# A change to a kernel

A Trainium2 kernel in raw Bass. Each change is traced through the code before it is run; then its result is given, and at the end why.

## The inputs

From the reference program:

~~~python
kernel_name = 'mk_macaron_d1_jaxref_r8_ea4a94'
~~~

The reference program's inputs, by name, type and shape:

~~~text
L0_attn_x: float32 [4, 1024, 128]
L0_attn_w_down_q: float32 [64, 128]
L0_attn_w_down_kv: float32 [64, 128]
L0_attn_w_up_q: float32 [1024, 64]
L0_attn_w_up_k: float32 [1024, 64]
L0_attn_w_up_v: float32 [1024, 64]
L0_attn_w_out: float32 [128, 1024]
L0_attn_ln_scale: float32 [128]
L0_attn_ln_bias: float32 [128]
L0_ffn_Wg: float32 [8, 128, 128]
L0_ffn_Wu: float32 [8, 128, 128]
L0_ffn_Wd: float32 [8, 128, 128]
L0_ffn_Wr: float32 [128, 8]
L0_ffn_temperature: float32 [1]
~~~

## The kernel

This version passes the check below. Parts that the changes do not touch are left out, as marked.

~~~python
from contextlib import ExitStack
import numpy as np
import concourse.bass as bass
from concourse import mybir
F32 = mybir.dt.float32
F16 = mybir.dt.float16
ALU = mybir.AluOpType
ACT = mybir.ActivationFunctionType
AX = mybir.AxisListType
B, S, D = 4, 1024, 128
H, DH = 16, 64
E, I = 8, 128
P = 128
T = B * S
NT = T // P
NQ = T // 512
TB = S // P
PAIRS = H // 2
UNITS = B * PAIRS
GROUPS = UNITS // 2
HALF = H * DH // 2
EPS = 1e-5
ZONE_LOW = float(0.5 - np.log(4.0 / 3.0))
CENTER = float(1.0 / np.e)
Z_LOW = float(np.log(ZONE_LOW / (1.0 - ZONE_LOW)))
MAX_SCALE = 64.0
def rope_tables():
    inv_freq = 1.0 / 10000.0 ** (np.arange(0, DH, 2, dtype=np.float32) / DH)
    freqs = np.outer(np.arange(S, dtype=np.float32), inv_freq)
    cos = np.concatenate([np.cos(freqs), np.cos(freqs)], -1)[:, ::2]
    sin = np.concatenate([np.sin(freqs), np.sin(freqs)], -1)[:, ::2]
    return np.stack([np.tile(cos.T[:DH // 2], (4, 1)), np.tile(sin.T[:DH // 2], (4, 1))], 1).astype(np.float32)
def up_columns(wq, wk):
    four = np.stack([np.transpose(w)[:, i::2] for w in (wq, wk) for i in range(2)], 1)
    return np.concatenate([four, four], 0)
def build(nc, x, wg, wu, wd, wr, temp, wdq, wdkv, wup_in, wuv, wo, lns, lnb, rope, out):
    with ExitStack() as ctx:
        def sb(name, shape, dt=F32):
            return ctx.enter_context(nc.sbuf_tensor(name, shape, dt))
        def sem(name):
            return ctx.enter_context(nc.semaphore(name))
        ps = ctx.enter_context(nc.psum_tensor("ps", [P, 8, 512], F32))
        xg = sb("xg", [P, B + 2, TB, D])
        xs = xg[:, 1:B + 1].rearrange("p b t d -> p (b t) d")
        ident = sb("ident", [P, P])
        ident16 = sb("ident16", [P, P], F16)
        xt_hi = sb("xt_hi", [P, T], F16)
        xt_lo = sb("xt_lo", [P, T], F16)
        w_ffn = {n: (sb(n + "_hi", [P, E, P], F16), sb(n + "_lo", [P, E, P], F16)) for n in ("wg", "wu")}
        wd32 = sb("wd32", [P, E, P])
        wd_hi, wd_lo = sb("wd_hi", [P, E, P], F16), sb("wd_lo", [P, E, P], F16)
        wr_hi, wr_lo = sb("wr_hi", [P, E], F16), sb("wr_lo", [P, E], F16)
        rtemp = sb("rtemp", [P, 1])
        rev = sb("rev", [P, E])
        GT = (B + 2) * TB
        stat6 = sb("stat6", [P, GT, 6])
        m_dif = sb("mean_dif", [P, GT])
# ... lines 58 to 64 stand in the diff
        cv_all = sb("cv_all", [P, NT, CV], F16)
        wc_hi = sb("wc_hi", [P, PAIRS, D], F16)
        wc_lo = sb("wc_lo", [P, PAIRS, D], F16)
        wup = sb("wup", [P, 4, 2, HALF], F16)
        wdn = sb("w_down_twice", [P, 2, 2, DH])
        lnsb = sb("lnsb", [P, 2])
        cs = sb("cs", [P, 2, S])
        big = 30 * 1024 - 800
        area = sb("area", [P, big])
        area_at = [0]
        def carve(n, dt=F32):
            words = n if dt is F32 else n // 2
            a = area[:, area_at[0]:area_at[0] + words]
            area_at[0] += words
            assert area_at[0] <= big, area_at
            return a if dt is F32 else a.bitcast(dt)
        FFN_WORDS, RING = 9 * 1024, 4
        area_at[0] = FFN_WORDS
        st = {n: carve(E * P) for n in ("wg", "wu")}
        st_up = carve(4 * HALF).rearrange("p (w n) -> p w n", w=4)
        st_v = carve(PAIRS * DH)
        st_o = carve(PAIRS * D)
        st_r = carve(E)
        staging_end = area_at[0]
        s_x = [sem(f"x_loaded_{n}") for n in range(B)]
        s_w = [sem(n + "_loaded") for n in ("wr", "wg", "wu", "wd")]
        s_up, s_small, s_rope = sem("up_w_loaded"), sem("small_loaded"), sem("rope_loaded")
        s_id, s_idz, s_c0 = sem("ident_ready"), sem("ident_zeroed"), sem("consts_ready")
        s_hi, s_lo, s_wc = sem("w_hi_done"), sem("w_lo_done"), sem("wc_product")
        s_wch, s_wcr = sem("wc_hi_done"), sem("wc_read")
        s_uph, s_upl = sem("up_hi_done"), sem("up_lo_done")
        s_wdh, s_wdl = sem("wd_hi_done"), sem("wd_lo_done")
        s_rt = sem("rtemp_done")
        x_v = x.rearrange("(n p) d -> p n d", p=P)
        split = [(st_r, wr_hi[:], wr_lo[:])] + [(st[n], *(t[:].rearrange("p e i -> p (e i)") for t in w_ffn[n]))
                                                for n in ("wg", "wu")]
        def load_sync(sp):
            def load_x(c):
                sp.dma_start(xs[:, 8 * c:8 * c + 8, :], x_v[:, 8 * c:8 * c + 8, :]).then_inc(s_x[c], 16)
            load_x(0)
            sp.dma_start(st_r, wr).then_inc(s_w[0], 16)
            sp.dma_start(st["wg"].rearrange("p (e i) -> p e i", e=E), wg.rearrange("e d i -> d e i")).then_inc(s_w[1], 16)
# ... lines 107 to 140 left out
        def constants(v):
# ... lines 142 to 146 left out
            nc.vector.memset(xg[:, B + 1], 0.0).then_inc(s_c0, 1)
            nc.vector.memset(mm[:], 0.0).then_inc(s_mmz, 1)
        def latent_out_product(pe):
            for g in range(2):
                for hh in range(2):
                    rows = slice(64 * hh, 64 * hh + 64)
                    for j in range(4 * g, 4 * g + 4):
                        last = nc.tensor.matmul(ps[rows, 6 + g, D * (j % 4):D * (j % 4) + D], st_v[rows, DH * j:DH * j + DH],
                                                st_o[rows, D * j:D * j + D], start=True, stop=True)
                last.then_inc(s_wc, 1)
        def latent_out_high(act, g):
            act.wait_ge(s_wc, g + 1)
            nc.scalar.copy(wc_hi[:, 4 * g:4 * g + 4, :], ps[:, 6 + g, :].rearrange("p (j d) -> p j d", d=D)).then_inc(s_wch, 1)
        def latent_out_low(v, g):
            v.wait_ge(s_wch, g + 1)
            nc.vector.tensor_tensor(wc_lo[:, 4 * g:4 * g + 4, :], ps[:, 6 + g, :].rearrange("p (j d) -> p j d", d=D),
                                    wc_hi[:, 4 * g:4 * g + 4, :], ALU.subtract).then_inc(s_wcr, 1)
        def up_high(act, w):
            act.wait_ge(s_up, 16)
            nc.scalar.copy(wup[:, w, 0, :], st_up[:, w, :]).then_inc(s_uph, 1)
        def down_high(act, n):
            act.wait_ge(s_w[3], 16)
            nc.scalar.copy(wd_hi[:, 4 * n:4 * n + 4, :], wd32[:, 4 * n:4 * n + 4, :]).then_inc(s_wdh, 1)
        def down_low(pool, n):
            pool.wait_ge(s_wdh, n + 1)
            part = slice(4 * n, 4 * n + 4)
            nc.gpsimd.tensor_tensor(wd_lo[:, part, :], wd32[:, part, :], wd_hi[:, part, :], ALU.subtract).then_inc(s_wdl, 1)
        def up_low(pool, n):
            pool.wait_ge(s_uph, n + 1)
            nc.gpsimd.tensor_tensor(wup[:, n, 1, :], st_up[:, n, :], wup[:, n, 0, :], ALU.subtract).then_inc(s_upl, 1)
        def inverse_root(link, v_eps, minus_half, root, tmp, result):
            i32 = mybir.dt.int32
            link(lambda: nc.vector.tensor_scalar(root.bitcast(i32), v_eps.bitcast(i32), -0.5, float(0x5F3759DF), ALU.mult, ALU.add))
            link(lambda: nc.vector.tensor_scalar(minus_half, v_eps, -0.5, None, ALU.mult), 2)
            for n in range(3):
                link(lambda: nc.vector.tensor_tensor(tmp, minus_half, root, ALU.mult))
                link(lambda: nc.vector.tensor_tensor(tmp, tmp, root, ALU.mult))
                link(lambda n=n: nc.vector.scalar_tensor_tensor(result if n == 2 else root, tmp, 1.5, root, ALU.add, ALU.mult))
        def chain(v, s, base):
            at = [0]
            def link(make, back=1):
                done = base + (at[0] + 1 - back)
                if done > 0:
                    v.wait_ge(s, done)
                make().then_inc(s, 1)
                at[0] += 1
            return link, at
        def norm(v, g, groups, s_chain, base, s_done, home, twice=False):
# ... lines 195 to 201 stand in the diff
                at[0] += 1
                nc.vector.bn_stats(stat6[:, g * TB + n, :], xj).then_inc(s_chain, 1)
            made = []
            def do(make, back=1):
                made.append(lambda: link(make, back))
            do(lambda: nc.vector.tensor_reduce(ms, stat6[:, at_g, 1:5:3], AX.X, ALU.add))
            do(lambda: nc.vector.tensor_reduce(vs, stat6[:, at_g, 2:6:3], AX.X, ALU.add), 2)
            do(lambda: nc.vector.scalar_tensor_tensor(md, m_e, 2.0, ms, ALU.mult, ALU.subtract), 2)
            do(lambda: nc.vector.scalar_tensor_tensor(md_, m_e, 2.0, ms, ALU.mult, ALU.subtract), 3)
            do(lambda: nc.vector.tensor_scalar(m_, ms, 0.5, None, ALU.mult), 4)
            do(lambda: nc.vector.scalar_tensor_tensor(md, md_, 0.25, md, ALU.mult, ALU.mult), 2)
            do(lambda: nc.vector.scalar_tensor_tensor(var_, vs, 1.0 / D, md, ALU.mult, ALU.add))
            do(lambda: nc.vector.tensor_scalar(v_e, var_, EPS, None, ALU.add))
            inverse_root(do, v_e, m_h, rt, tm, rt)
            if twice:
                do(lambda: nc.vector.tensor_tensor(v_e, var_, rt, ALU.mult))
                do(lambda: nc.vector.tensor_tensor(v_e, v_e, rt, ALU.mult))
                do(lambda: nc.vector.tensor_scalar(v_e, v_e, EPS, None, ALU.add))
                inverse_root(do, v_e, m_h, rt2, tm, var_)
                do(lambda: nc.vector.tensor_tensor(both, var_, rt, ALU.mult))
                do(lambda: nc.vector.scalar_tensor_tensor(nmb, m_, -1.0, both, ALU.mult, ALU.mult))
            count = TB * groups + len(made)
            def last():
                assert at[0] == count, at
                v.wait_ge(s_chain, base + count)
                if twice:
                    nc.vector.tensor_scalar(plus1, rt, 1.0, None, ALU.add)
                nc.vector.scalar_tensor_tensor(nm, m_, -1.0, rt, ALU.mult, ALU.mult).then_inc(s_done, 1)
            return [lambda n=n: stats(n) for n in range(TB * groups)] + made + [last], base + count
        area_at[0] = 0
        qk = {n: carve(4 * S, F16).rearrange("p (u h n) -> p u h n", u=2, h=2) for n in ("Q1", "K1")}
        here, area_at[0] = area_at[0], big - (2 * 2 * S + TB * P)
        assert area_at[0] >= staging_end
        qk.update({n: carve(4 * S, F16).rearrange("p (u h n) -> p u h n", u=2, h=2) for n in ("Q2", "K2")})
        cx = carve(TB * P).rearrange("p (t n) -> p t n", t=TB)
        s_qz = sem("qk_zeroed")
        def clear(v, n):
            if n > 8:
                v.wait_ge(s_qz, 8)
                nc.vector.memset(qk["K2"][64:65, (n - 9) // 2, (n - 9) % 2, :], -MAX_SCALE).then_inc(s_qz, 1)
                return
            if n < 8:
# ... lines 244 to 263 left out
        mm = sb("max_columns", [P, 2, P])
# ... lines 265 to 272 left out
        def ffn(name, at):
# ... lines 274 to 285 left out
            def temporaries(p):
                bank, small = (5, ps[:, 4, 8 * GT:8 * GT + 3 * TB]) if first else (6, ps[:, 7, 256:256 + 3 * TB]) if p == 0 else (5, r678)
# ... lines 288 to 296 left out
            s_ch, s_rstd = sem(name + "_norm_chain"), sem(name + "_rstd")
# ... lines 298 to 301 left out
            s_wr, s_wt = sem(name + "_w_rows"), sem(name + "_w_rows_stored")
            s_wa = [sem(f"{name}_w_on_all_{n}") for n in range(RING)]
            s_wo = sem(name + "_w_rows_out")
            w_out = nc.dram_tensor(name + "_w_rows_in_dram", (B, E, S), F32).ap()
# ... lines 306 to 317 left out
            def in_fp32(i):
                return first or i >= 16 * B - 2 or i < 16 * (B - 1) and i % 16 in WHOLE
# ... lines 320 to 325 left out
            def turns(body):
                for t in range(B):
                    body(t, t == B - 1)
            def sync(sp):
                o_v = out.rearrange("(n p) d -> p n d", p=P)
                def weights_to_all(i, t, k):
                    if k == 0:
                        sp.wait_ge(s_wo, 16 * (t + 1))
                    if i < by_product:
                        return
                    if i >= RING:
                        sp.wait_ge(s_gw, i - (RING - 1))
                    row = w_out[t, k % E, 512 * (k // E):512 * (k // E) + 512].unsqueeze(0)
                    sp.dma_start(w_all[:, i % RING, :], row.broadcast_to([P, 512])).then_inc(s_wa[i % RING], 16)
                def rows_out(t):
                    sp.wait_ge(s_wt, t + 1)
                    sp.dma_start(w_out[t].rearrange("e (n q) -> (e n) q", q=P), w_rows[0:E * TB, t % 2, :]).then_inc(s_wo, 16)
                def write_out(n0, n1, added):
                    sp.wait_ge(s_y, added)
                    sp.dma_start(o_v[:, n0:n1, :], xs[:, n0:n1, :]).then_inc(s_out, 16)
                def turn(t, last):
                    for k in range(16):
                        weights_to_all(t * 16 + k, t, k)
                        if not last and k == (15 if first else 15):
                            rows_out(t + 1)
                        if not first and t > 0 and k == 8:
                            write_out(TB * (t - 1), TB * t, 2 * t + 1)
                def end():
                    if first:
                        sp.wait_ge(s_rope, 16)
                    else:
                        write_out(TB * (B - 1), TB * (B - 1) + 4, 2 * B)
                        write_out(TB * (B - 1) + 4, TB * B, 2 * B + 1)
                        sp.wait_ge(s_out, (B + 1) * 16)
                start = [lambda: load_sync(sp)] if first else []
                return start + [lambda: rows_out(0)], [lambda: turns(turn), end]
            def tensor(pe, early=()):
                def transpose(p, a):
                    pe.wait_ge(s_xn, 2 * p + (a + 1))
                    if a == 1 and not (first and p == 0):
                        pe.wait_ge(s_xlo, 2 * p + 1)
                    elif first and p > 0:
# ... lines 368 to 373 stand in the diff
                def router(p):
                    pe.wait_ge(s_xlo, 2 * p + 2)
                    if not first and p > 0:
                        pe.wait_ge(s_y, 2 * p - 1)
                    for j in range(TB):
                        cols = bass.ds(p * S + P * j, P)
                        for k, (a, b) in enumerate(((xt_hi, wr_hi), (xt_hi, wr_lo), (xt_lo, wr_hi))):
                            last = nc.tensor.matmul(ps[:, 7, E * j:E * j + E], a[:, cols], b[:],
                                                    start=(j == 0 and k == 0), stop=(k == 2), skip_group_check=True)
                    last.then_inc(s_z, 1)
                def weight_rows(p):
                    pe.wait_ge(s_routed, p + 1)
                    if first and p > 0:
                        pe.wait_ge(s_y, 2 * p)
                    nc.tensor.transpose(ps[0:E * TB, 6 if first or p == 0 else 5, 0:P], w_by_expert.rearrange("p e t -> p (e t)"), ident[:]).then_inc(s_wr, 1)
                def row_on_all(k):
                    if k == 0:
                        pe.wait_ge(s_wt, 1)
                    for j in range(4):
                        one = ident[0:E * TB, TB * k + j:TB * k + j + 1].broadcast_to([E * TB, P])
                        last = nc.tensor.matmul(ps[:, row_bank[k], P * j:P * j + P], one, w_rows[0:E * TB, 0, :],
                                                start=(j == 0), stop=True, skip_group_check=True)
                    last.then_inc(s_row, 1)
                def gate_up(i, t, k):
                    e, b = k % E, k % 2
                    cols = bass.ds(t * S + 512 * (k // E), 512)
                    for w_h, w_l, bank, read, done in ((g_hi, g_lo, b, s_si, s_g), (u_hi, u_lo, up_bank(i), s_hw, s_u)):
                        if bank < 2 or first:
                            if i >= 2:
                                pe.wait_ge(read, i - 1)
                        elif i >= 3 and in_fp32(i - 3):
                            pe.wait_ge(s_hw, i - 2)
                        elif i >= 3:
                            pe.wait_ge(s_hl, halves_up_to(i - 3))
                        elif i == 2:
                            pe.wait_ge(s_cx, 4 * B * PAIRS + 1)
                        o = ps[:, bank, :]
                        nc.tensor.matmul(o, w_h[:, e, :], xt_hi[:, cols], start=True, stop=False)
                        nc.tensor.matmul(o, w_h[:, e, :], xt_lo[:, cols], start=False, stop=False)
                        nc.tensor.matmul(o, w_l[:, e, :], xt_hi[:, cols], start=False, stop=True).then_inc(done, 1)
                def down(i, t, k, last_turn):
                    e, b = k % E, k % 2
                    if k == 0:
                        pe.wait_ge(s_wt, t + 1)
# ... lines 418 to 427 left out
                    for j in range(4):
                        o, tokens = ps[:, 6 + k // E, P * j:P * j + P], slice(P * j, P * j + P)
# ... lines 430 to 439 left out
                def turn(t, last):
                    for k in range(16):
# ... lines 442 to 460 left out
                        if not first and t < B - 2 and k == 15:
# ... lines 462 to 483 left out
                start = [lambda: transpose(0, 0), lambda: transpose(0, 1), lambda: router(0), lambda: weight_rows(0),
                         lambda: gate_up(0, 0, 0), lambda: gate_up(1, 0, 1), lambda: pe.wait_ge(s_wt, 1)]
                return start, [lambda: pe.sem_inc(s_dn, 2), lambda: turns(turn)]
            def scalar(act):
                def normed(p, a):
                    act.wait_ge(s_rstd, min(p + 1, 3) if first else 1 + p // 3)
# ... lines 490 to 511 left out
                def rows(p):
                    act.wait_ge(s_wr, p + 1)
                    nc.scalar.copy(w_rows[0:E * TB, p % 2, :], ps[0:E * TB, 6 if first or p == 0 else 5, 0:P]).then_inc(s_wt, 1)
# ... lines 515 to 519 left out
                def turn(t, last):
                    for k in range(16):
# ... lines 522 to 535 left out
                        if not last:
                            if first and k in (0, 1):
                                normed(t + 1, k)
                            if not first and t < B - 2 and k in (8, 8 + 1):
# ... lines 540 to 582 left out
            def vector(v):
# ... lines 584 to 595 left out
                def route(p):
# ... lines 597 to 603 left out
                    def do(make, back=1):
                        parts.append(lambda: link(make, back))
                    parts.append(lambda: v.wait_ge(s_ex, p + 1))
# ... lines 607 to 609 left out
                    parts.append(lambda: v.wait_ge(s_zr, p + 1))
# ... lines 611 to 616 left out
                    do(lambda: tr(r3, t0, AX.X, ALU.max), 2)
                    do(lambda: ts(r1, r0, 1e-8, None, ALU.is_lt), 2)
                    do(lambda: tt(oh, t0, wide(r3), ALU.is_equal), 2)
                    do(lambda: stt(fbm, oh, -4.0, fb_all, ALU.mult, ALU.add))
                    do(lambda: tr(r4, fbm, AX.X, ALU.max))
                    do(lambda: tt(fb, fb_all, wide(r1), ALU.mult), 2)
                    do(lambda: tt(t1, fbm, wide(r4), ALU.is_equal), 2)
                    do(lambda: tt(t1, t1, idx, ALU.mult))
                    do(lambda: tr(r5, t1, AX.X, ALU.max))
                    do(lambda: tt(t1, t1, wide(r5), ALU.is_equal))
                    do(lambda: tt(oh2, oh, t1, ALU.add))
                    do(lambda: tt(t0, fb, oh2, ALU.mult))
                    do(lambda: tt(w, w, t0, ALU.add))
                    do(lambda: tr(r6, w, AX.X, ALU.add))
                    do(lambda: ts(r6, r6, 1e-8, None, ALU.max))
                    do(lambda: nc.vector.reciprocal(r7, r6))
                    def normalized():
                        assert at[0] == ROUTE_LINKS, at
                        v.wait_ge(s_rc, p * ROUTE_LINKS + ROUTE_LINKS)
                        tt(w_by_expert.rearrange("p e t -> p t e"), w, wide(r7), ALU.mult).then_inc(s_routed, 1)
                    return parts + [normalized]
                def add_y(t, a):
                    v.wait_ge(s_dn, t * 16 + (10 if a == 0 else 2))
                    xq = xg[:, bass.ds(t + (1 - a), 1), 4 * a:4 * a + 4, :].rearrange("p b t d -> p (b t) d")
                    y_ = ps[:, 6 + a, :].rearrange("p (t d) -> p t d", d=D)
                    nc.vector.scalar_tensor_tensor(xq, y_, 0.5, xq, ALU.mult, ALU.add).then_inc(s_y, 1)
                norm_at = [0]
                def low_half(i):
                    v.wait_ge(s_hh, halves_up_to(i))
                    if i >= 1:
                        v.wait_ge(s_dn, i)
                    nc.vector.tensor_tensor(hw_lo[:, i % 3, :], ps[:, up_bank(i), :], hw_hi[:, i % 3, :], ALU.subtract).then_inc(s_hl, 1)
                def weighted_here(k):
                    v.wait_ge(s_si, k + 1)
                    v.wait_ge(s_row, k + 1)
                    nc.vector.tensor_tensor(gw[:, k, :], gate[:, k, :], ps[:, row_bank[k], :], ALU.mult).then_inc(s_gw, 1)
                def turn(t, last):
                    between, after_ = ({k: [] for k in range(16)} for _ in range(2))
                    after_[1 if first else 2].append((lambda: add_y(t, 1)) if t > 0 else (lambda: v.sem_inc(s_y, 1)))
                    after_[9 if first else 10].append(lambda: add_y(t, 0))
                    if not last:
                        between[3 if first else 1].append(lambda: lo(t + 1, 0))
                        between[5 if first else 3].append(lambda: lo(t + 1, 1))
# ... lines 660 to 667 stand in the diff
                                    if parts:
                                        after_[k].append(parts.pop(0))
                            assert not parts, len(parts)
                    if first and t >= 2:
                        parts, an_at[0] = norm(v, *((1, 2) if t == 2 else (3, 1)), s_an, an_at[0], s_ann, in_psum, True)
                        parts[0] = lambda stats=parts[0]: (v.wait_ge(s_y, 2 * t + 1), stats())
                        for k in range(1, 16):
                            mine, others = [parts.pop(0) for _ in range(min(4, len(parts)))], after_[k]
                            after_[k] = []
                            if k == 1:
                                after_[k].append(others.pop(0))
                            while mine or others:
                                for some in (others, mine):
                                    if some:
                                        after_[k].append(some.pop(0))
                        assert not parts
                    if first and last:
                        for k in range(13):
                            after_[2 + k].append(lambda k=k: clear(v, k))
                    for k in range(16):
                        i, b = t * 16 + k, k % 2
                        if i < by_product:
                            weighted_here(k)
                        for f in between[k]:
                            f()
                        if not first and i > 0 and not in_fp32(i - 1):
                            low_half(i - 1)
                        v.wait_ge(s_gw, i + 1)
                        v.wait_ge(s_u, i + 1)
                        if first:
                            v.wait_ge(s_dn, i + 1)
                        elif in_fp32(i) and i >= 1:
                            v.wait_ge(s_dn, i)
                        h = hw[:, i % HW, :] if in_fp32(i) else ps[:, up_bank(i), :]
                        nc.vector.tensor_tensor(h, gw[:, b, :], ps[:, up_bank(i), :], ALU.mult).then_inc(s_hw, 1)
                        for f in after_[k]:
                            f()
                def rest():
                    turns(turn)
                    add_y(B, 1)
                if not first:
                    parts, norm_at[0] = norm(v, 1, 3, s_ch, 0, s_rstd, ps[:, 6, 0:8 * GT].rearrange("p (c n) -> p c n", c=8))
                    return parts + [lambda: lo(0, 0), lambda: lo(0, 1), lambda: logits(0)] + route(0), [rest]
                def normed_here():
                    v.wait_ge(s_rstd, 1)
                    for n in range(4, TB):
                        at_n = slice(TB + n, TB + n + 1)
                        last = nc.vector.tensor_scalar(xn[:, 1, n - 4, :], xg[:, 1, n, :], rstd[:, at_n], nmr[:, at_n], ALU.mult, ALU.add)
                    last.then_inc(s_xnd, 1)
                def start():
                    constants(v)
                    v.wait_ge(s_x[0], 16)
                    parts, at_ = norm(v, 1, 1, s_ch, 0, s_rstd, in_psum)
# ... lines 721 to 725 left out
                    v.wait_ge(s_rt, 1)
                    lo(0, 0)
                    lo(0, 1)
                    logits(0)
                    v.wait_ge(s_x[1], 16)
                    v.wait_ge(s_c0, 13)
                    norm_parts, norm_at[0] = norm(v, 2, 1, s_ch, at_, s_rstd, in_psum)
                    route_parts = route(0)
                    for f in norm_parts[:TB]:
                        f()
                    for n, f in enumerate(route_parts):
                        f()
                        if n == WC_AT:
                            latent_out_low(v, 0)
                    latent_out_low(v, 1)
                    for f in norm_parts[TB:]:
                        f()
                    for c in (2, 3):
                        v.wait_ge(s_x[c], 16)
                return [start], [rest]
            return (sync, tensor, scalar, gpsimd, vector), (s_si, s_hw, s_y)
        s_out = sem("out_written")
        s_an, s_ann = sem("attention_norm_chain"), sem("attention_norms")
        an_at = [0]
        (first_sync, first_tensor, first_scalar, first_gpsimd, first_vector), (s_si1, s_hw1, s_y1) = ffn("f1", 0)
        s_yr, s_yn, s_yT = sem("y_residual"), sem("yn_done"), sem("yT_done")
        s_h32 = sem("h32_done")
        s_lat, s_lhi, s_llo = sem("latents_product"), sem("latents_hi"), sem("latents_lo")
        spare = p_lo.rearrange("p s n -> p (s n)").bitcast(F32)
        yn = spare[:, 0:1024].rearrange("p (s j d) -> p s j d", s=2, j=4)
        h32 = spare[:, 1024:2048].rearrange("p (s n) -> p s n", s=2)
        SUMS, CASTS, LOWS = {1: (6, 1), 7: (7, 0), 9: (7, 1), 15: (8, 0)}, {2: 6, 10: 7}, {3: (6, 0), 5: (6, 1), 11: (7, 0), 13: (7, 1)}
        CHUNKS = 4 * GROUPS
        STEPS = 16
        def tiles(kind, off, hd, *span):
            return [(kind, off, hd, i) for i in range(*span)]
        letters = {"a": tiles("A", 0, 1, 10, 16), "b": tiles("A", 1, 0, 16), "c": tiles("A", 1, 1, 10),
                   "r": [("R", n, 0, i) for n in (7, 8) for i in range(2)],
                   "T": tiles("OT", -1, 0, 2), "P": tiles("OP", -1, 0, 2), "m": tiles("M", 0, 1, 1), "n": tiles("M", 1, 0, 1)}
        of_letter = {c: list(tiles_) for c, tiles_ in letters.items()}
        pe_order = ("axapayq apxaqay xTpqym pTxqryb xybpq rpbxqy bxPbpyqbP xpbybq bxbybpq bxbypbq bxcybpq pxncqcy rxcypq pcrxyq cxcpqy xcpcqcy").split()
        dve_order = ("aaaL aSCaa TtLm Ttrb bL rbS bPbLbPC bb bbb LbbSb bCcbL ncc rc LcrS cc LCccc").split()
        plan = {s: [letters[c].pop(0) for c in step if c not in "xypq"] for s, step in enumerate(pe_order)}
        assert not any(letters.values())
        letters = {"r": [("R", n, 0, i) for n in range(7) for i in range(2)], "a": tiles("A", 0, 0, 16), "m": tiles("M", 0, 0, 1),
                   "b": tiles("A", 0, 1, 10)}
        pe_start = "rtrlrtrrrrrlrtrrrlttlaaaaaalaataaaaatrblbaarblabmbbbSbbb"
        dve_start = "NNlrrlrrNrrrrrrrlNlraaaalaaaaaaaaalrbbaalrbabmlbbbbbb"
        act_start = "nnfhxnfhncfcxcnnfchhfxnfxchxhncffhxxxh"
        pool_start = "ssossoososssoooossososoos"
        before = [letters[c].pop(0) for c in pe_start if c in letters]
        assert not any(letters.values())
        read_before = {item: n + 1 for n, item in enumerate(before)}
        after = [("OT", -1, 0, 0), ("OT", -1, 0, 1), ("OP", -1, 0, 0), ("OP", -1, 0, 1)]
        def items(s, left):
            u = UNITS - 1 - left
            return [i for i in plan[s] if (2 * u + i[1] < CHUNKS if i[0] == "R" else i[1] <= left)]
        def read_by(item, left):
            return [i for s in range(STEPS) for i in items(s, left)].index(item) + 1
        def buffer_of(c):
            return ((c // 4) % 2, 2)[(c // 2) % 2], slice(512 * (c % 2), 512 * (c % 2) + 512)
        def rotation_read(c):
            if c < 7:
                return read_before[("R", c, 0, 1)]
            u = (c - 7) // 2
            n = len(before) + sum(len(items(s, UNITS - 1 - v)) for v in range(u) for s in range(STEPS))
            return n + read_by(("R", c - 2 * u, 0, 1), UNITS - 1 - u)
        def run_units(prologue, unit):
            prologue()
            n = len(before)
            for u in range(UNITS):
                left = UNITS - 1 - u
                unit(u, u % 2, left, n, n % 2)
                n += sum(len(items(s, left)) for s in range(STEPS))
            return n
        (sync, tensor, scalar, gpsimd, vector), _ = ffn("f2", ra_at)
        LATE_PE, LATE_ACT = {7: 2, 8: 1, 14: 1}, {6: 2, 7: 1, 8: 1, 9: 1, 14: 1}
        EARLY_DVE = {s: 1 for s in range(4, 16)}
        LATE_DVE = {1: 4, 2: 14, 3: 2, 6: 1, 8: 1, 9: 4, 10: 6, 11: 4, 12: 2, 13: 4, 14: 7}
        with nc.Block() as block:
            @block.tensor
            def _(pe):
                late, second = tensor(pe)
                def misc(item, u, k, n, par, ot_read=None):
                    kind, off, hd, i = item
                    w, slot = u + off, (k + off) % 2
                    bank = ps[:, 6 + par, :]
                    if n >= 2:
                        pe.wait_ge(s_mr, n - 1)
                    if kind == "R":
                        c = 2 * u + off
                        kind_, half_ = (c // 2) % 2, c % 2
                        if c < 7:
                            pe.wait_ge(s_llo, 3 * half_ + kind_ + 1)
                        which = 2 * kind_ + i
                        j0, t0 = P * ((c // 4) % 4), S * (c // 16) + 512 * half_
# ... lines 822 to 847 left out
                def scores(u, k, s, kk):
# ... lines 849 to 852 left out
                    keys, qs = slice(P * kt, P * kt + P), slice(512 * qh, 512 * qh + 512)
# ... lines 854 to 896 left out
                def transposes_early():
                    pe.wait_ge(s_si1, 16 * B - 1)
                    transposes(0)
                def latents_early():
                    pe.wait_ge(s_hw1, 16 * B - 1)
                    pe.wait_ge(s_si1, 16 * B)
                    pe.wait_ge(s_ann, 2)
# ... lines 904 to 906 left out
                def prologue():
                    todo, qt, ql = list(before), 1, 1
                    pe.wait_ge(s_y1, 2 * B + 1)
                    pe.wait_ge(s_uph, 4)
                    pe.wait_ge(s_upl, 4)
                    for c in pe_start:
# ... lines 913 to 972 left out
            def _(v):
# ... lines 974 to 976 left out
                def misc(item, u, k, n, par):
# ... lines 978 to 985 left out
                            v.wait_ge(s_rc, 2 * (c - 1))
                        nc.vector.tensor_tensor(ra[:, c % 2, i, :], bank, cos, ALU.mult)
                        nc.vector.tensor_tensor(rb[:, c % 2, 1 - i, :], bank, sin, ALU.mult).then_inc(s_mr, 1)
                    elif kind == "A":
                        qt, kh = i // 2, i % 2
                        nc.vector.tensor_reduce(mx[:, hd, kh, qt:qt + 1], bank, AX.X, ALU.max).then_inc(s_mr, 1)
                        if i == 15:
                            v.wait_ge(s_mr, n + 1)
                            nc.vector.tensor_reduce(mm[:, hd, 0:8], mx[:, hd].rearrange("p k q -> p q k"), AX.X,
                                                    ALU.max).then_inc(s_mm, 1)
                    elif kind == "M":
                        if w > 0:
                            v.wait_ge(s_mrow, (w * 2 + hd) * 16)
                        nc.vector.tensor_scalar(mt[0:8, hd, :], bank[0:8, 0:P], 1.0 / MAX_SCALE, None, ALU.mult).then_inc(s_mr, 1)
                    elif kind == "OT":
                        c_ = slice(4 * i, 4 * i + 4)
                        nc.vector.tensor_copy(cxt_hi[:, c_, :], bank.rearrange("p (t n) -> p t n", t=4)).then_inc(s_oh, 1)
                    else:
                        grp = (u + (off + PAIRS)) // PAIRS
                        xo = xg[:, bass.ds(grp, 1), 4 * i:4 * i + 4, :].rearrange("p b t d -> p (b t) d")
                        nc.vector.tensor_tensor(xo, xo, bank.rearrange("p (t d) -> p t d", d=D), ALU.add).then_inc(s_mr, 1)
                def context_low(item, u, par):
                    i = item[3]
                    c_ = slice(4 * i, 4 * i + 4)
                    v.wait_ge(s_oh, u * 2 + (i + 1))
                    nc.vector.tensor_tensor(cxt_lo[:, c_, :], ps[:, 6 + par, :].rearrange("p (t n) -> p t n", t=4), cxt_hi[:, c_, :],
                                            ALU.subtract).then_inc(s_mr, 1)
                def low(g, s):
                    v.wait_ge(s_ea, (g + 1) // 2)
                    v.wait_ge(s_e16, g + 1)
                    nc.vector.tensor_tensor(p_lo[:, s % 4, 0:512], ps[:, 2, :], p_hi[:, s % 4, 0:512],
                                            ALU.subtract).then_inc(s_pd, 1)
                def latents_low(q):
                    cols = slice(512 * q, 512 * q + 512)
                    for k, dst in enumerate((cq_t, ckv_t)):
                        v.wait_ge(s_lhi, 3 * q + k + 1)
                        nc.vector.tensor_tensor(dst[64:128, cols], ps[64:128, 2 + 2 * k + q % 2, :], dst[64:128, cols],
                                                ALU.subtract).then_inc(s_llo, 1)
                    v.wait_ge(s_lhi, 3 * q + 3)
                    cvt = cv_all[:, 4 * q:4 * q + 4, :]
                    both = ps[:, 1, 0:256].rearrange("p (t r) -> p t r", r=DH)
                    nc.vector.tensor_tensor(cvt[:, :, DH + 1:CV], both, cvt[:, :, 0:DH], ALU.subtract).then_inc(s_llo, 1)
                def prologue():
# ... lines 1029 to 1035 stand in the diff
                            for part in norm_parts[:11]:
                                part()
                            del norm_parts[:11]
                        elif c == "l":
                            latents_low(ql)
                            ql += 1
                        else:
                            n = len(before) - len(todo)
                            misc(todo.pop(0), 0, 0, n, n % 2)
                    assert not todo and ql == NQ and not norm_parts
                def row_sums(u, grp):
                    o = ps[:, 4 + grp % 2, 0:4 * (DH + 1)].rearrange("p (t r) -> p t r", r=DH + 1)
                    v.wait_ge(s_pv, u * STEPS + (4 * grp + 4))
                    v.wait_ge(s_cx, u * 4 + (grp + 2))
                    nc.vector.reciprocal(rsum, o[:, :, DH]).then_inc(s_rs, 1)
                def context(u, grp):
                    hd, qh = grp // 2, grp % 2
                    o = ps[:, 4 + grp % 2, 0:4 * (DH + 1)].rearrange("p (t r) -> p t r", r=DH + 1)
                    v.wait_ge(s_rs, u * 4 + (grp + 1))
                    nc.vector.tensor_tensor(cx[:, 4 * qh:4 * qh + 4, DH * hd:DH * hd + DH], o[:, :, 0:DH],
                                            rsum.unsqueeze(2).broadcast_to([P, 4, DH]), ALU.mult).then_inc(s_cx, 1)
                def unit(u, k, left, n, par):
                    for s in range(STEPS):
                        todo = items(s, left)
                        grp = (u, s // 4 - 1) if s > 3 else (u - 1, 3)
                        for c in dve_order[s]:
                            if c == "L":
                                low(u * STEPS + (s + 1 - s % 2), s + 1 - s % 2)
                            elif c == "S":
                                if u > 0 or s > 3:
                                    row_sums(*grp)
                            elif c == "C":
                                if u > 0 or s > 3:
                                    context(*grp)
                            elif c == "t":
                                context_low(converted, u, 1 - par)
                            elif todo and todo[0] in of_letter.get(c, ()):
                                converted = todo.pop(0)
                                par = 1 if left == 0 and s > 1 else par
                                misc(converted, u, k, n, par)
                                n, par = n + 1, 1 - par
                        assert not todo
                        if left < 3:
# ... lines 1079 to 1095 left out
            def _(act):
# ... lines 1097 to 1122 left out
                def normed(q):
                    if q >= 2:
                        act.wait_ge(s_yT, q - 1)
                    if q % 2 == 0 and q != 2:
                        act.wait_ge(s_ann, max(1, q // 2))
# ... lines 1128 to 1143 left out
                def latents_high(q):
                    cols = slice(512 * q, 512 * q + 512)
# ... lines 1146 to 1151 left out
                def prologue():
                    act.wait_ge(s_small, 144)
                    done = dict.fromkeys("nxfhc", 0)
                    for c in act_start:
# ... lines 1156 to 1172 left out
            def _(pool):
# ... lines 1174 to 1193 left out
                def prologue():
                    done = dict.fromkeys("so", 0)
                    for c in pool_start:
# ... lines 1197 to 1254 left out
def kernel(L0_attn_x, L0_attn_w_down_q, L0_attn_w_down_kv, L0_attn_w_up_q, L0_attn_w_up_k, L0_attn_w_up_v, L0_attn_w_out,
# ... lines 1256 to 1266 left out
    for n in _INS:
        a = np.ascontiguousarray(given[n])
        arrays["in_" + n] = a
        args.append(nc.dram_tensor("in_" + n, a.shape, mybir.dt.from_np(a.dtype), kind="ExternalInput").ap())
    args.append(nc.dram_tensor("out_x", (T, D), F32, kind="ExternalOutput").ap())
    build(nc, *args)
    r = run_bass_kernel_spmd(nc, [arrays], core_ids=[0])
    return np.reshape(r.results[0]["out_x"], (B, S, D))
~~~

## The check

Each version is built for the chip and then run in the instruction-level simulator with its race detector on. The run must end, and the outputs must be finite and agree with the reference within bounds. A version can fail by a data race, a semaphore race, a deadlock, NaN or inf, wrong values, a read of memory that it has not written, or a refusal by the build. The simulator fills memory that was never written with NaN and refuses most reads of bytes that still belong to an earlier tile.

## Change 1, to the kernel above

~~~diff
--- before.py
+++ after.py
@@ -58,7 +58,6 @@
         tanh_bias = sb("tanh_bias", [P, 2])
         rstd, nmr, rstd2, rr, nmrr, rstd_1 = (
             sb(n, [P, GT]) for n in ("rstd", "minus_mean_rstd", "rstd2", "rstd_both", "minus_mean_both", "rstd_plus_1"))
-        in_sbuf = sb("chain_temporaries", [P, 8, GT])
         in_psum = ps[:, 4, 0:8 * GT].rearrange("p (c n) -> p c n", c=8)
         cq_t, ckv_t = xt_hi, xt_lo
         CV = 2 * DH + 1
@@ -195,7 +194,8 @@
             link, at = chain(v, s_chain, base)
             at_g = slice(g * TB, (g + groups) * TB)
             rt, nm, rt2, both, nmb, plus1, md = (t[:, at_g] for t in (rstd, nmr, rstd2, rr, nmrr, rstd_1, m_dif))
-            ms, vs, md_, m_, var_, v_e, m_h, tm = (home[:, c, at_g] for c in range(8))
+            at_h = at_g if home.shape[2] == GT else slice(0, TB * groups)
+            ms, vs, md_, m_, var_, v_e, m_h, tm = (home[:, c, at_h] for c in range(8))
             m_e = stat6[:, at_g, 1]
             def stats(n):
                 xj = xg[:, g + n // TB, n % TB, :]
@@ -368,6 +368,8 @@
                         pe.wait_ge(s_y, 2 * p - 1)
                     elif p > 0:
                         pe.wait_ge(s_wt, p)
+                        if p == 2:
+                            pe.wait_ge(s_rstd, 2)
                     for j in range(4):
                         last = nc.tensor.transpose(ps[:, transposed(p, a), P * j:P * j + P], xn[:, a, j, :], ident[:])
                     last.then_inc(s_xT, 1)
@@ -660,8 +662,12 @@
                         after_[6 if first else 4].append(lambda: logits(t + 1))
                         jobs = [(route(t + 1), {k: 8 for k in range(7, 11)} if first else {k: 6 for k in range(5, 12)})]
                         if t == 0:
-                            jobs.append((norm(v, *((3, 2) if first else (4, 1)), s_ch, norm_at[0], s_rstd, in_psum if first else in_sbuf)[0],
+                            jobs.append((norm(v, *((3, 2) if first else (4, 1)), s_ch, norm_at[0], s_rstd,
+                                              in_psum if first else ps[:, 5, 0:8 * GT].rearrange("p (c n) -> p c n", c=8))[0],
                                          {0: 4, 2: 4, 3: 4, 4: 4, 5: 4, 11: 5, 12: 5, 13: 5, 14: 5}))
+                            if not first:
+                                chain_start = jobs[-1][0][TB]
+                                jobs[-1][0][TB] = lambda: (v.wait_ge(s_wt, 2), chain_start())
                         for parts, n_after in jobs:
                             for k in range(16):
                                 for _ in range(n_after.get(k, 0)):
@@ -1029,7 +1035,7 @@
                     v.sem_inc(s_cx, 2)
                     v.wait_ge(s_y1, 2 * B + 1)
                     v.wait_ge(s_rope, 16)
-                    norm_parts = norm(v, B, 1, s_an, an_at[0], s_ann, in_sbuf, True)[0]
+                    norm_parts = norm(v, B, 1, s_an, an_at[0], s_ann, ps[:, 1, 256:512].rearrange("p (c n) -> p c n", c=8), True)[0]
                     todo, ql = list(before), 0
                     for c in dve_start:
                         if c == "N":
~~~

### Trace

1. The diff, hunk by hunk.
 - Hunk 1 removes the SBUF scratch `in_sbuf` [P, 8, GT], with GT = 6*8 = 48.
 - Hunk 2 adds `at_h` in `norm`. The eight temporaries are indexed by `at_g` when the home has 48 columns, else by `slice(0, TB * groups)`.
 - Hunk 3 adds `pe.wait_ge(s_rstd, 2)` in `transpose` for p == 2, in the branch with `pe.wait_ge(s_wt, p)`.
 - Hunk 4 moves the turn-0 norm of the second FFN (group 4) to `ps[:, 5, 0:8 * GT]`, and wraps part number TB of it with `v.wait_ge(s_wt, 2)`.
 - Hunk 5 moves the attention norm of group B to `ps[:, 1, 256:512]`, bank 1.

2. Remaining users of the removed name. The printed uses of `in_sbuf` are the two call sites, and both are rewritten. SBUF only shrinks, by 8*48*4 = 1536 bytes per partition.

3. Shapes. For the second FFN, 384 columns over c=8 give n=48, so `at_h = at_g = slice(32, 40)`. For attention, 256 columns over c=8 give n=32, not 48, so `at_h = slice(0, 8)`, inside 32. The existing homes `in_psum` and `ps[:, 6, 0:8 * GT]` also have n=48 and keep their indices. Bank 5 uses 384*4 = 1536 bytes of 2048. All fit.

4. Operand legality. Does any link now take two PSUM tensor inputs? The Trainium skill's PSUM page says that VectorE reads a second PSUM input as zeros.
 - `md` takes `m_e` (SBUF) and `ms` (PSUM). The squared term takes `md_` (PSUM) and `md` (SBUF).
 - `var_` takes `vs` (PSUM) and `md` (SBUF).
 - Each `inverse_root` product takes `minus_half` or `tmp` (PSUM) with `root`, which is `rt` or `rt2` in SBUF.
 - With `twice`, `v_e` takes `var_` or `v_e` (PSUM) with `rt`; `both` takes `var_` with `rt`; `nmb` takes `m_` with `both`.
 One PSUM input each, and every write is 4 bytes wide. This closes.

5. Written before read: `ms`, `vs`, `md_`, `m_`, `var_`, `v_e`, `m_h` and `tm` are each produced by an earlier link of the same chain, and `link` waits on `s_chain` for it. No unwritten column is read.

6. The new wait in hunk 4: where in Vector program order does it land? `norm` returns `[stats]*TB*groups + made + [last]`. With groups = 1 there are 8 stats. `made` holds 8 links before the root and 2 + 3*3 = 11 in it, 19 in all; with `last` there are 28 parts. Index TB = 8 is the first made link, the reduction into `ms`.

7. Placement by the unchanged table `{0: 4, 2: 4, 3: 4, 4: 4, 5: 4, 11: 5, ...}`:
 - k=0 takes parts 0 to 3, and k=2 takes parts 4 to 7.
 - k=3 takes parts 8 to 11, so the wrapped part 8 is in `after_[3]` of turn 0.
 - k=4 takes 12 to 15, k=5 takes 16 to 19, k=11 takes 20 to 24, k=12 takes 25 to 27.
 For the first FFN (2 groups, 16 stats) the chain would begin only at k=5, but the wrap applies only `if not first`, so the 8-stat case is the relevant one.

8. Who brings `s_wt` to 2? The printed increment is in `rows(p)`: `nc.scalar.copy(w_rows[...]).then_inc(s_wt, 1)`, after `act.wait_ge(s_wr, p + 1)`. `rows(0)` gives 1 and `rows(1)` gives 2. The consumers agree: `rows_out(t)` waits for `t + 1`, and `down` waits for `t + 1` at k == 0.
 - `s_wr` = 2 comes from `weight_rows(1)`, which first does `pe.wait_ge(s_routed, 2)`.
 - `s_routed` = 2 comes from `normalized()` of `route(1)`, on the Vector engine itself.

9. Where does `route(1)` stand in Vector order? In turn 0, `jobs[0]` is `(route(t + 1), ... {k: 6 for k in range(5, 12)})` for the second FFN, so its parts are in `after_[5]` to `after_[9]` and `normalized` is its last part. `logits(1)` is in `after_[4]`. Both follow `after_[3]`.
 Could `jobs` order put the route part ahead? It orders parts only within one k. The emission loop runs `for k in range(16)` and calls `for f in after_[k]: f()`, so every part of k=3 is issued before k=4.

10. Could anything else satisfy the wait? Before turn 0 only `route(0)` runs, which leads to `s_routed` = 1 and `s_wt` = 1. No printed line adds another increment to `s_wt`, and the `t + 1` waits fit one increment per pass. The cycle: Vector at turn 0, k=3 waits for `s_wt` >= 2; Scalar's `rows(1)` waits for `s_wr` >= 2; Tensor's `weight_rows(1)` waits for `s_routed` >= 2; that increment is behind the blocked Vector wait. It holds on every schedule. Had the chain started at k=12, after `route(1)`, the wait could have been met; the table puts it at k=3.

11. Hunk 3. `transpose(2, 0)` waits for `s_rstd` >= 2. The start norm gives 1 and the turn-0 norm's `last` (part 27, k=12) gives 2. This orders the scratch before the transposes if they use bank 5; `transposed` is left out. It is also downstream of the blocked chain, so it never gets its second increment.

12. Hunk 5. Bank 1 holds the latents in columns 0:256, read by `latents_low`; scratch takes 256:512. The bytes are disjoint, but the skill's PSUM page counts two engines in one bank and quadrant as a collision.
 - `dve_start` is `NNlrrlrrNrrrrrrrlNl`, with 44 parts in four N of 11. The third N follows `latents_low(1)` and precedes two rotations that Tensor's eighth `r` needs before its `l` for q=2, so it is separated.
 - The fourth N stands between `latents_low(2)` and `latents_low(3)`. Tensor's `l` for q=3 follows its twelfth `r`, which needs only `s_mr` >= 10, and Vector has issued 11 rotations by then. No printed line holds that Tensor write off the fourth N.
 - The first two N against the Scalar read for q=0 are likewise not visibly ordered.
 The bodies of the Tensor latents and `latents_high` are left out, so this stays a possible bank conflict, not an established one.

13. Ranking. The bank-1 question comes earlier in run time but depends on left-out waits and on same-bank, disjoint-column accesses being flagged. The Vector wait at turn 0, k=3 of the second FFN is a certain self-dependence: the engine waits for work that only its own later instructions enable. The forecast is a hang, with a bank conflict in the attention prologue as the lesser alternative.

Verdict before the run: it deadlocks (chance of passing: 3 in 100).

### Result

The version failed with a data race.

~~~text
PsumBankConflict: PSUM bank conflict (core 0): DVE WRITE(ps) and the earlier Activation READ(ps) both use PSUM bank 1, partitions 0-31, and nothing orders them: the earlier instruction is Activation instruction #153 and engine DVE is only synchronized with Activation instructions through #150.
Prior Instruction I-30145 : ACT TensorCopy wait:S[latents_product]>=3 out=[dt.float16@cv_all_set:[[4128, 128], [129, 4], [1, 64]]] in=[dt.float32@ps_set+512:[[4096, 128], [1, 256]]]  update:S[latents_hi]++1
Current Instruction I-24283 : DVE TensorReduce wait:S[attention_norm_chain]>=102 out=[dt.float32@ps_set+768:[[4096, 128], [1, 8]]] in=[dt.float32@stat6_set+193:[[288, 128], [6, 8], [3, 2]]] op=AluOpType.add axis=AxisListType.X  update:S[attention_norm_chain]++1
~~~

## Trying a fix

Step 12 found it: Activation #153, the q=0 read of bank 1, is unordered with the first N's DVE write at `ps_set+768`; DVE is synchronized only through #150. Scratch must leave bank 1. Step 10's `s_wt` cycle also needs the chain placed after `route(1)`.

~~~diff
--- before.py
+++ after.py
@@ -665,5 +665,5 @@
                             jobs.append((norm(v, *((3, 2) if first else (4, 1)), s_ch, norm_at[0], s_rstd,
                                               in_psum if first else ps[:, 5, 0:8 * GT].rearrange("p (c n) -> p c n", c=8))[0],
-                                         {0: 4, 2: 4, 3: 4, 4: 4, 5: 4, 11: 5, 12: 5, 13: 5, 14: 5}))
+                                         {0: 4, 2: 4, 3: 4, 4: 4, 5: 4, 11: 5, 12: 5, 13: 5, 14: 5} if first else {0: 4, 2: 4, 15: 20}))
                             if not first:
                                 chain_start = jobs[-1][0][TB]
@@ -1036,5 +1036,6 @@
                     v.wait_ge(s_y1, 2 * B + 1)
                     v.wait_ge(s_rope, 16)
-                    norm_parts = norm(v, B, 1, s_an, an_at[0], s_ann, ps[:, 1, 256:512].rearrange("p (c n) -> p c n", c=8), True)[0]
+                    stats_read = stat6[:].rearrange("p n s -> p (n s)")[:, 6 * TB:14 * TB]
+                    norm_parts = norm(v, B, 1, s_an, an_at[0], s_ann, stats_read.rearrange("p (c n) -> p c n", c=8), True)[0]
                     todo, ql = list(before), 0
                     for c in dve_start:
~~~

Words 48 to 111 of `stat6` hold statistics of groups 1 and 2, already consumed; group 4 begins at word 192, so the 64 scratch words are free and no bank is shared. In the second FFN, 8 statistics parts stay early and 20 follow `route(1)` at k=15. The main risk is left-out placement: `rows(1)` must not need later Vector work, and Tensor's transpose now waits for that chain. Chance of passing: 77 in 100.

The patched version passed the check.

The pass confirms that the two hunks together suffice; neither was run alone, and the hang was never seen in a run. The patched version was not run on a chip. It cures the bank conflict and keeps the saved SBUF, but attention scratch leaves PSUM and the second FFN's 20 chain parts lose their interleaving. That k=15 suits `rows(1)` rested on left-out lines. A separate 64-word SBUF scratch would also remove the bank conflict. The sentence "Scratch must leave bank 1." is too strict: waits that order every other engine's access to bank 1 against the scratch links would remove the conflict too. Neither was run.

## Why change 1 failed

The Trainium skill's PSUM page makes the bank and the 32-partition quadrant the unit of conflict between engines, so disjoint columns give no protection. Before the change the temporaries lay in SBUF, outside every PSUM bank. By that page a chip would be harmed whenever the two accesses overlap: `PSUM_COLLISION`, wrong reads. How often they overlap is not run.

The trace in hindsight. Step 12 saw the place but left it "possible" because of left-out bodies, and step 13 added a doubt about disjoint columns. An order of the ACT read before the DVE write needs a DVE wait, and the printed `prologue`, `norm` and `chain` lines show every one from the start of the `prologue` to this link. The PSUM page, cited in step 12, already settles the columns.

Step 13 then put the second FFN's hang above it, although it granted that bank 1 comes earlier in the run; a checker that stops at the first fault reports that one.

The hang of steps 6 to 10 recounts correctly from the printed lines: part 8 falls at k=3, before `route(1)`. No run showed it by itself. The patched version lacks that cycle, since part 8 now falls at k=15, behind the last route part.

To carry over. When scratch moves from SBUF into part of a PSUM bank, list every other engine's access to that bank in the same quadrants, whatever its columns, find the wait that puts each one before or after the scratch accesses, and rank faults by run order.
